# A change to a kernel

A Trainium2 kernel in raw Bass. Each change is traced through the code before it is run; then its result is given, and at the end why.

## The inputs

From the reference program:

~~~python
kernel_name = 'mk_xattn_ffn_d2_seqx_r8_4cdc60'
~~~

The reference program's inputs, by name, type and shape:

~~~text
x: float32 [2, 512, 128]
ctx_1024: float32 [2, 77, 128]
mask_Bx1x1xS2_if1: int32 [2, 1, 1, 77]
L0_xattn_Wq: float32 [128, 128]
L0_xattn_bq: float32 [128]
L0_xattn_Wk: float32 [128, 128]
L0_xattn_bk: float32 [128]
L0_xattn_Wv: float32 [128, 128]
L0_xattn_bv: float32 [128]
L0_xattn_Wo: float32 [128, 128]
L0_xattn_bo: float32 [128]
L0_ffn_rW1: float32 [64, 128]
L0_ffn_rb1: float32 [64]
L0_ffn_ln_g: float32 [64]
L0_ffn_ln_b: float32 [64]
L0_ffn_rW2: float32 [8, 64]
L0_ffn_rb2: float32 [8]
L0_ffn_qW: float32 [8, 128, 128]
L0_ffn_qb: float32 [8, 128]
L0_ffn_kW: float32 [8, 128, 128]
L0_ffn_kb: float32 [8, 128]
L0_ffn_vW: float32 [8, 128, 128]
L0_ffn_vb: float32 [8, 128]
L0_ffn_oW: float32 [8, 128, 128]
L0_ffn_ob: float32 [8, 128]
L1_xattn_W: float32 [128, 128]
L1_xattn_b: float32 [128]
L1_ffn_Wqkv: float32 [6, 128, 3072]
L1_ffn_q_scale: float32 [6, 64]
L1_ffn_k_scale: float32 [6, 64]
L1_ffn_Wo: float32 [6, 1024, 128]
L1_ffn_ln_g: float32 [6, 128]
L1_ffn_ln_b: float32 [6, 128]
L1_ffn_W1: float32 [6, 128, 682]
L1_ffn_b1: float32 [6, 682]
L1_ffn_W2: float32 [6, 341, 128]
L1_ffn_b2: float32 [6, 128]
~~~

## The kernel

This version passes the check below. Parts that the changes do not touch are left out, as marked.

~~~python
from contextlib import ExitStack
import concourse.bass as bass
from concourse import mybir
F32 = mybir.dt.float32
BF16 = mybir.dt.bfloat16
I32 = mybir.dt.int32
ALU = mybir.AluOpType
ACT = mybir.ActivationFunctionType
AX = mybir.AxisListType
B, S, E, SC = 2, 512, 128, 77
NT = B * S // 128
TB = S // 128
H, DH = 16, 8
HG = 4
NE, RH = 8, 64
DEPTH, HL, DL, W = 6, 16, 64, 32
INNER = HL * DL
HP = HL // 2
FI = 341
FC = ((0, 128), (128, 128), (256, 85))
# ... lines 21 to 24 left out
class Memory:
    def __init__(self, nc, ctx):
        self.nc, self.ctx = nc, ctx
# ... lines 28 to 39 left out
        self.PM = self.ps("PM", [128, 2, 512])
        self.PV = self.ps("PV", [128, 512])
        self.PX = self.ps("PX", [128, 512])
    def within(self, ctx):
        self.ctx = ctx
        return self
    def sb(self, name, shape, dt=F32):
        return self.ctx.enter_context(self.nc.sbuf_tensor(name, shape, dt))
    def ps(self, name, shape):
        return self.ctx.enter_context(self.nc.psum_tensor(name, shape, F32))
    def sem(self, name):
        return self.ctx.enter_context(self.nc.semaphore(name))
class Chain:
    def __init__(self, eng, sem):
        self.eng, self.sem, self.n = eng, sem, 0
# ... lines 55 to 62 left out
class Event:
    def __init__(self, sem, per, credit=0):
        self.sem, self.per, self.credit = sem, per, credit
    def at(self, layer, idx):
        return layer * self.per + (idx + 1 + self.credit)
class Norm:
    def __init__(self, m, name, src, dst, transposed=True):
        self.m, self.src, self.dst, self.transposed = m, src, dst, transposed
# ... lines 71 to 104 left out
def stage_a(nc, shared, d):
    with ExitStack() as ctx:
        m = shared.within(ctx)
        X, XNT, CTX, CTXT, PA, PM, PV, PX = m.X, m.XNT, m.CTX, m.CTXT, m.PA, m.PM, m.PV, m.PX
        WQ, WK, WV = (m.sb(n, [128, HG * 128]) for n in ("WQ", "WK", "WV"))
        WO = m.sb("WO", [128, HG, E])
        BQ, BK = m.sb("BQ", [128, HG]), m.sb("BK", [128, HG])
# ... lines 112 to 114 left out
        QT, V = m.sb("QT", [128, B, HG, S]), m.sb("V", [SC, B, HG * 128])
        KT = m.sb("KT", [128, B, HG, 4, SC])
        P = m.sb("P", [128, 2, H, SC])
# ... lines 118 to 128 left out
        mixed, mixed_out = m.sem("a_mixed"), m.sem("a_mixed_out")
        projected, added = m.sem("a_projected"), m.sem("a_added")
        NPROJ = 2 * HG + 1
        with nc.Block() as block:
# ... lines 133 to 204 left out
            def _(act):
# ... lines 206 to 212 left out
                for b in range(B):
                    for i in range(NPROJ):
                        k = b * NPROJ + i
                        act.wait_ge(prod, k + 1)
                        if i == NPROJ - 1:
                            ins = nc.scalar.activation(V[:, b, :], PA[0:SC, k % 4, :], ACT.Copy)
                        elif i % 2 == 0:
                            ins = nc.scalar.activation(QT[:, b, i // 2, :], PA[:, k % 4, :], ACT.Identity, bias=BQ[:, i // 2:i // 2 + 1])
                        else:
                            for j in range(4):
                                r = slice(32 * j, 32 * j + 32)
                                ins = nc.scalar.activation(KT[r, b, i // 2, j, :], PA[r, k % 4, 0:SC], ACT.Identity, bias=BK[r, i // 2:i // 2 + 1])
# ... lines 225 to 276 left out
def stage_b_router(nc, shared, d, GATE):
    with ExitStack() as ctx:
        m = shared.within(ctx)
        X, XNT, PA, PM, PV, PX = m.X, m.XNT, m.PA, m.PM, m.PV, m.PX
# ... lines 281 to 396 left out
KQ = TERMS * DH
# ... lines 398 to 416 left out
def use(e, g, what):
    first = isinstance(e, int) and e == 0
    last = isinstance(e, int) and e == NE - 1
    before = len(EARLY) if first else len(EARLY) - 3 + e * USES
# ... lines 421 to 423 left out
def stage_b_experts(nc, shared, d, GATE):
    with ExitStack() as ctx:
        m = shared.within(ctx)
        X, XNT, PA, PM, PV, PX = m.X, m.XNT, m.PA, m.PM, m.PV, m.PX
# ... lines 428 to 447 left out
        filled, drained = m.sem("e_filled"), m.sem("e_drained")
# ... lines 449 to 453 left out
        mixed, mixed_out = m.sem("e_mixed"), m.sem("e_mixed_out")
# ... lines 455 to 457 left out
        with nc.Block() as block:
            @block.sync
            def _(sp):
                def load(dst, name, e, signal):
# ... lines 462 to 465 left out
                def take_out(e, b):
                    k = e * B + b
                    for i in range(2):
                        sp.wait_ge(parted, k * 2 + (i + 1))
                        for part, (at, n) in enumerate(RUNS):
                            for r in range(2):
                                x = PARTS[64 * r:64 * r + 64, i]
                                src = x[:, part:part + 1, :].broadcast_to([64, n, S]) if i == 0 else x[:, 0:n, :]
# ... lines 474 to 510 left out
            def _(pool):
                gp = nc.gpsimd
                def split(e, b, first_use):
                    for i in range(2):
# ... lines 515 to 524 left out
                        pool.sem_inc(pool_passed, 1)
# ... lines 526 to 528 left out
                def split_maxima(e, g):
                    k, x = e * NG + g, NM[:, g % 2]
                    pool.wait_ge(maxed, k * 16 + 16)
                    pool.sem_inc(pool_passed, 1)
# ... lines 533 to 536 left out
                    pool.sem_inc(pool_passed, 1)
# ... lines 538 to 560 left out
            def _(pe):
                def scratch(n):
                    if not (isinstance(n, int) and n == 1):
                        pe.wait_ge(drained, n - 1)
                def proj(e, b, what, n):
# ... lines 566 to 569 left out
                    pe.matmul(PX[:, :], lhsT=w[:, 0:E], rhs=XNT[:, b * S:(b + 1) * S], start=True, stop=True).then_inc(filled, 1)
                def values(e, b, n):
# ... lines 572 to 577 left out
                    mm.then_inc(filled, 1)
                def turn4(src, n):
# ... lines 580 to 583 left out
                    mm.then_inc(filled, 1)
# ... lines 585 to 587 left out
                def out_proj(e, n, b):
# ... lines 589 to 594 left out
                    mm.then_inc(filled, 1)
                def query_major(e, g, s, rs=(0, 1)):
                    t, hp, b = s // 2, 2 * (g % HG) + 1 - s % 2, g // HG
                    if g % HG == 0 and s == 0 and 0 in rs:
                        pe.wait_ge(spread, (e * B + b) * SPREAD + SPREAD)
                    for r in rs:
# ... lines 601 to 603 left out
                        pe.matmul(PM[:, r, :], lhsT=QX[64 * r:64 * r + KQ, b, hp, t * 128:(t + 1) * 128],
                                  rhs=KX[64 * r:64 * r + KQ, b, hp, :], start=True, stop=True).then_inc(qscored, 1)
                def key_major(e, g, s):
                    f = (e * NG + g) * 8 + s
                    kt, pair, b = s // 2, s % 2, g // HG
                    hp = 2 * (g % HG) + pair
# ... lines 610 to 617 left out
                def mix(e, g, kt):
# ... lines 619 to 625 left out
                    mm.then_inc(mixed, 1)
# ... lines 627 to 683 left out
            def _(act):
                s_ = nc.scalar
                def exps(e, g, s):
                    kt, pair, k = s // 2, s % 2, (e * NG + g) * 4
                    act.wait_ge(kscored, (e * NG + g) * 8 + (s + 1))
                    if not (isinstance(k, int) and k + kt < 4):
                        act.wait_ge(mixed, k + (kt - 3))
                    s_.activation(PT[:, kt, pair * 2 * S:(pair + 1) * 2 * S], PA[:, 2 * pair:2 * pair + 2, :].rearrange("p a b -> p (a b)"),
                                  ACT.Exp, scale=SCALE).then_inc(exped, 1)
                def proj_out(e, b, what, n):
                    k = (e * B + b) * 2
                    act.wait_ge(filled, n)
# ... lines 696 to 698 left out
                    s_.activation(Q32[:, i, :], PX[:, :], ACT.Identity, bias=bias[:, :]).then_inc(drained, 1)
                def values_out(b, n):
                    act.wait_ge(filled, n)
                    s_.activation(VP[:, b, :, :, 0:DH], PX[:, :].rearrange("p (t h d) -> p t h d", t=TB, h=H), ACT.Copy).then_inc(drained, 1)
                def rows_out(e, g, n):
                    k = e * NG + g
                    act.wait_ge(filled, n)
                    if not (isinstance(k, int) and k < 2):
                        act.wait_ge(rows_in, (k - 1) * 64)
                    s_.activation(ROWS[:, g % 2, :], PX[0:12, :], ACT.Copy).then_inc(drained, 1)
                def rows_sent(g, n):
                    act.wait_ge(drained, n)
                    for j in range(4):
                        at = 64 * (j % 2) + KQ
                        act.dma_start(QX[at:at + 3, g // HG, 2 * (g % HG) + j // 2, :], ROWS[3 * j:3 * j + 3, g % 2, :]).then_inc(rows_in, 16)
                def mix_out(k, g):
                    act.wait_ge(mixed, 4 * k + 4)
                    s_.activation(AVS[:, g % 2, :], PV[:, :], ACT.Copy).then_inc(mixed_out, 1)
                def ont_out(n):
                    act.wait_ge(filled, n)
                    s_.activation(ONT[:, :], PX[:, :], ACT.Copy).then_inc(drained, 1)
# ... lines 720 to 752 left out
            def _(dve):
                v = nc.vector
                def maxima(e, g, s):
                    t, pair = s // 2, 1 - s % 2
                    for r in range(2):
                        j = 2 * pair + r
                        dve.wait_ge(qscored, (e * NG + g) * 16 + (2 * s + r + 1))
                        v.tensor_reduce(NM[:, g % 2, t, j, 0:1], PM[:, r, :], AX.X, ALU.max, negate=True).then_inc(maxed, 1)
                def normalise(e, g, n, k):
                    b, hg = g // HG, g % HG
                    dve.wait_ge(filled, n)
# ... lines 764 to 769 left out
                    v.tensor_tensor(ON[:, b, :, hg * 32:(hg + 1) * 32].rearrange("p t (j d) -> p t j d", j=4), av[:, :, :, 0:DH],
                                    bc(RSG[:, :, :], 3, [128, TB, 4, DH]), ALU.mult).then_inc(drained, 1)
                def add_out(b, n):
                    dve.wait_ge(filled, n)
                    x = X[:, b * TB:(b + 1) * TB, :]
                    v.tensor_tensor(x, x, PX[:, :].rearrange("p (t e) -> p t e", t=TB), ALU.add).then_inc(drained, 1)
                def slot(e, g, first, last):
# ... lines 777 to 779 left out
                    for s in range(8):
# ... lines 781 to 783 left out
                        elif not (last and g >= NG - 2):
# ... lines 785 to 787 left out
                        if s == 4 and g == 0:
                            v.tensor_copy(GC[:, :], GATE[:, :, bass.ds(e, 1)].rearrange("p n o -> p (n o)")).then_inc(gates, 1)
# ... lines 790 to 803 left out
def stage_c(nc, shared, d, V):
    with ExitStack() as ctx:
        m = shared.within(ctx)
        X, XNT, CTX, CTXT, PA, PM, PX = m.X, m.XNT, m.CTX, m.CTXT, m.PA, m.PM, m.PX
        WT, BIAS = m.sb("CW", [128, E]), m.sb("CBIAS", [128, E])
        P, PT, CO = m.sb("CP", [128, NT, SC]), m.sb("CPT", [SC, NT * 128]), m.sb("CO", [128, NT * 128])
        MAX, SUM, REC = m.sb("CMAX", [128, NT]), m.sb("CSUM", [128, NT]), m.sb("CREC", [128, NT])
        norm = Norm(m, "c_norm", X, m.XN)
        names = "loaded scored shifted exped weighted turned turned_out mixed mixed_out projected step"
        q = {x: m.sem("c_" + x) for x in names.split()}
        with nc.Block() as block:
# ... lines 815 to 821 stand in the diff
                sp.dma_start(BIAS[:, :], d["c_b"].partition_broadcast(128)).then_inc(q["loaded"], 16)
            @block.tensor
            def _(pe):
                norm.tensor(pe)
                for b in range(B):
                    pe.wait_ge(norm.done, b + 1)
                    for t in range(TB):
                        n = b * TB + t
                        mm = pe.matmul(PA[:, b, t * 128:t * 128 + SC], lhsT=XNT[:, n * 128:(n + 1) * 128], rhs=CTXT[:, b * SC:(b + 1) * SC],
# ... lines 831 to 833 left out
                for n in range(NT):
                    mm = turn(m, pe, PM[0:SC, n // TB, (n % TB) * 128:(n % TB + 1) * 128], P[:, n, :])
                mm.then_inc(q["turned"], 1)
                pe.wait_ge(q["turned_out"], 1)
                for b in range(B):
                    mm = pe.matmul(PA[:, 2 + b, :], lhsT=CTX[:, b, :], rhs=PT[:, b * S:(b + 1) * S], start=True, stop=True)
                mm.then_inc(q["mixed"], 1)
                pe.wait_ge(q["mixed_out"], 1)
                pe.wait_ge(q["loaded"], 32)
                for n in range(NT):
                    mm = pe.matmul(PM[:, n // TB, (n % TB) * 128:(n % TB + 1) * 128], lhsT=CO[:, n * 128:(n + 1) * 128], rhs=WT[:, :],
# ... lines 845 to 847 left out
            def _(act):
# ... lines 849 to 853 left out
                s.activation(PT[:, :].rearrange("p (b q) -> p b q", b=B), PM[0:SC, :, :], ACT.Copy).then_inc(q["turned_out"], 1)
                act.wait_ge(q["mixed"], 1)
                s.activation(CO[:, :].rearrange("p (b q) -> p b q", b=B), PA[:, 2:4, :], ACT.Copy).then_inc(q["mixed_out"], 1)
            @block.vector
            def _(dve):
# ... lines 859 to 863 left out
                dve.wait_ge(q["scored"], 1)
                chain.link(v.tensor_reduce(MAX[:, :], sc, AX.X, ALU.max))
                v.tensor_tensor(P[:, :, :], sc, bc(MAX[:, :], 2, wide), ALU.subtract).then_inc(q["shifted"], 1)
                dve.wait_ge(q["exped"], 1)
                chain.link(v.tensor_reduce(SUM[:, :], P[:, :, :], AX.X, ALU.add))
                chain.link(v.reciprocal(REC[:, :], SUM[:, :]))
                v.tensor_tensor(P[:, :, :], P[:, :, :], bc(REC[:, :], 2, wide), ALU.mult).then_inc(q["weighted"], 1)
                dve.wait_ge(q["projected"], 1)
# ... lines 872 to 877 stand in the diff
    order = []
    for k in range(NT + 5):
# ... lines 880 to 885 stand in the diff
            at = 10 * (c + 1)
            if k <= NT:
                order.append((k, at, "proj", (k, c)))
            if c == 0 and 0 <= o < NT:
                order.append((k, at + -1, "pturn", o))
            if c == 1 and 0 <= s < NT:
                order.append((k, at + 1, "exp", s))
            if c == 2 and 0 <= s < NT:
                order.append((k, at + 3, "weigh", s))
            if c in (1, 2) and 0 <= o < NT:
                order.append((k, at + 4, ("mix", "oturn")[c - 1], o))
            if c == 3 and 0 <= o < NT:
                order.append((k, at + 5, "out", o))
            for b in range(B):
# ... lines 900 to 906 stand in the diff
class Bank:
    def __init__(self, filled, drained, uses):
        self.filled, self.drained = filled, drained
        self.first, self.body, self.last = ([(back, u) for back, name, n in order for u in uses(name, n)] for order in (FIRST, BODY, LAST))
    def number(self, layer, use_):
        back = int((1, use_) in self.body)
        body = layer + back
        if isinstance(body, int) and body == 0:
            return self.first.index((back, use_)) + 1
        before = (body - 1) * len(self.body) + len(self.first)
        if isinstance(body, int) and body == DEPTH:
            return before + (self.last.index((back, use_)) + 1)
        return before + (self.body.index((back, use_)) + 1)
def stage_d(nc, shared, d, V, out):
    with ExitStack() as ctx:
        m = shared.within(ctx)
        X, Y, PA, PM, PV, PX = m.X, m.Y, m.PA, m.PM, m.PV, m.PX
        WQKV, WO = m.sb("DWQKV", [128, 3 * INNER]), m.sb("DWO", [128, HP, E])
# ... lines 925 to 927 left out
        SCL, ROT = m.sb("DSCL", [128, 4, DL]), m.sb("DROT", [128, 4, TB, DL])
        TAB = m.sb("DTAB", [128, 4, TB, DL])
        MASK = m.sb("DMASK", [128, 2, DL])
        HALF = m.sb("DHALF", [128, 8])
        XS = m.sb("DXS", [128, B, W + S])
        RAW, SQ = m.sb("DRAW", [128, 2, 512]), m.sb("DSQ", [128, 2, 512])
        R1, R2, QR = m.sb("DR1", [128, 2, 512]), m.sb("DR2", [128, 2, 512]), m.sb("DQR", [128, 4, 512])
        SS, RN = m.sb("DSS", [128, 2, 8]), m.sb("DRN", [128, 2, 8])
        QT = m.sb("DQT", [128, 2, HP, 128])
# ... lines 937 to 942 stand in the diff
        norm = Norm(m, "d_norm", X, Y, transposed=False)
        step, padded, const = m.sem("d_step"), m.sem("d_padded"), m.sem("d_const")
# ... lines 945 to 950 stand in the diff
        tables = ev("tables", 1)
        def bank(name, uses):
# ... lines 953 to 959 stand in the diff
        joined, rooted = ev("joined", 4 * NT), ev("rooted", 4 * NT)
        roped = ev("roped", 4 * NT, 2)
        turned, turned_out = ev("turned", 4 * NT, 4), ev("turned_out", 4 * NT, 1)
        scored, masked, maxed = ev("scored", NT), ev("masked", NT, 1), ev("maxed", NT)
        shifted, exped, wsum, wrec = (ev(x, NT) for x in ("shifted", "exped", "wsum", "wrec"))
        pturned, pturned_out, mixed, weighted = (ev(x, 2 * NT) for x in ("pturned", "pturned_out", "mixed", "weighted"))
        oturned, ot_out = ev("oturned", 2 * NT, 4), ev("ot_out", 2 * NT, 2)
        added = ev("added", NT)
        xs = bank("xs", lambda name, n: [(name, n)] if name in ("shift", "f1a") else [])
        xl_made, xlt_out = ev("xl_made", B), ev("xlt_out", B)
        stat, aggr, lifted, fstd = ev("stat", B), ev("aggr", B), ev("lifted", B), ev("fstd", B)
        y_half, y_done = ev("y_half", B), ev("y_done", B, B)
        with nc.Block() as block:
            @block.sync
            def _(sp):
                def early(i):
                    sp.dma_start(WQKV[:, :], d["WqkvR"][i].rearrange("o p n -> (o p) n")).then_inc(w_in, 16)
                    sp.dma_start(SCL[:, :, :], d["scales"][i].broadcast_to([128, 4, DL])).then_inc(s_in, 16)
                flat = lambda x: x.rearrange("o p n -> (o p) n")
                def output(i):
                    sp.dma_start(WO[:, :, :].rearrange("p h e -> p (h e)"), flat(d["WoR"][i])).then_inc(o_in, 16)
                def late(i):
                    for dst, src in ((W1[:, :], flat(d["W1"][i])), (W2[:, :, :].rearrange("p c e -> p (c e)"), flat(d["W2R"][i])),
                                     (COLS[:, :], flat(d["cols"][i])), (B2[:, :], d["b2R"][i].broadcast_to([128, E]))):
# ... lines 984 to 1001 stand in the diff
            @block.gpsimd
            def _(pool):
                g = nc.gpsimd
                g.memset(HALF[:, :], -0.5).then_inc(padded, 1)
                g.memset(XS[:, :, :], 0.0).then_inc(padded, 1)
                g.memset(KT[:, :, :, 0:W], 0.0).then_inc(padded, 1)
                pool.wait_ge(padded, 3)
                pool.wait_ge(const, 32)
                pool.sem_inc(roped.sem, roped.credit)
                def piece(layer, name, n):
                    if name == "shift" and n == 0:
                        pool.wait_ge(s_in, layer * 16 + 16)
                        pool.wait_ge(rotated.sem, rotated.at(layer, -1))
                        pool.sem_inc(pool_passed, 1)
                        for i in range(4):
                            ins = g.tensor_tensor(TAB[:, i, :, :], ROT[:, i, :, :], bc(SCL[:, i, :], 1, [128, TB, DL]), ALU.mult)
                        ins.then_inc(tables.sem, 1)
                    elif name == "proj" and n[0] < NT:
                        k = 4 * n[0] + n[1]
                        r1, r2, rn = (x[:, k % 2, :] for x in (R1, R2, RN))
                        qr = QR[:, k % 4, :]
                        pool.wait_ge(rotated.sem, rotated.at(layer, k))
                        pool.wait_ge(turned.sem, turned.at(layer, k - 4))
                        g.tensor_tensor(qr, r1, r2, ALU.add).then_inc(joined.sem, 1)
                        pool.wait_ge(floored.sem, floored.at(layer, k))
                        g.tensor_tensor(rn, rn, HALF[:, 0:8], ALU.pow).then_inc(rooted.sem, 1)
                        pool.wait_ge(joined.sem, joined.at(layer, k))
                        pool.wait_ge(rooted.sem, rooted.at(layer, k))
                        g.tensor_tensor(qr.rearrange("p (h e) -> p h e", h=8), qr.rearrange("p (h e) -> p h e", h=8),
                                        bc(rn, 2, [128, 8, DL]), ALU.mult).then_inc(roped.sem, 1)
                    elif name == "f1b":
                        pool.wait_ge(lifted.sem, lifted.at(layer, n))
                        g.tensor_tensor(m.RSTD[:, 0:TB], m.STD[:, 0:TB], HALF[:, 0:TB], ALU.pow).then_inc(fstd.sem, 1)
                for back, name, n in FIRST:
                    piece(0, name, n)
                with pool.Fori(1, DEPTH) as layer:
                    for back, name, n in BODY:
                        piece(layer - back, name, n)
                for back, name, n in LAST:
                    piece(DEPTH - back, name, n)
            @block.tensor
            def _(pe):
                for e in (turned, oturned):
                    pe.sem_inc(e.sem, e.credit)
                pe.wait_ge(padded, 3)
                def piece(layer, name, n):
                    def wait(e, idx):
                        pe.wait_ge(e.sem, e.at(layer, idx))
                    def free(bank_, use_):
                        number = bank_.number(layer, use_)
                        if not (isinstance(number, int) and number == 1):
                            pe.wait_ge(bank_.drained, number - 1)
                    def proj(n, c):
                        b, t = divmod(n, TB)
                        wv = WQKV[:, 2 * INNER:].rearrange("p (h r e) -> p r h e", r=2, e=DL)
                        k = 4 * n + c
                        if n < NT:
                            if t == 0 and c == 0:
                                pe.wait_ge(xs.drained, xs.number(layer, ("shift", b)))
                            if k == 0:
                                pe.wait_ge(w_in, layer * 16 + 16)
                            free(pm0, ("qk", k))
                            pe.matmul(PM[:, 0, :], lhsT=XS[:, b, W + t * 128:W + (t + 1) * 128], rhs=WQKV[:, c * 512:(c + 1) * 512],
                                      start=True, stop=True).then_inc(pm0.filled, 1)
                        if n:
                            wait(roped, k - 4)
                            wait(turned_out, k - 5)
# ... lines 1069 to 1081 stand in the diff
                        wait(masked, n - 1)
                        pe.sem_inc(pe_passed, 1)
                        for hp in range(HP):
                            for w in range(4):
                                for par in range(2):
                                    r = slice(64 * par, 64 * par + 64)
                                    mm = pe.matmul(PA[32 * w:32 * w + 32, par, hp * DL:(hp + 1) * DL],
                                                   lhsT=QT[r, n % 2, hp, w * W:(w + 1) * W],
                                                   rhs=KT[r, b, hp, t * 128 + w * W:t * 128 + (w + 2) * W], start=True, stop=True)
                        mm.then_inc(scored.sem, 1)
                    def pturn(n):
                        wait(exped, n)
                        for q in range(2):
                            wait(ot_out, 2 * (n - 1) + q)
                            for i in range(4):
                                hp = 4 * q + i
                                src = P[:, n % 2, 2 * hp:2 * hp + 2, :].rearrange("p h k -> p (h k)")
                                mm = turn(m, pe, PA[:, 2 + q, i * 128:(i + 1) * 128], src)
# ... lines 1100 to 1111 stand in the diff
                        for q in range(2):
                            wait(weighted, 2 * n + q)
                            for i in range(4):
                                hp = 4 * q + i
                                src = P[:, n % 2, 2 * hp:2 * hp + 2, :].rearrange("p h k -> p (h k)")
                                mm = turn(m, pe, PA[:, 2 + q, i * 128:(i + 1) * 128], src)
                            mm.then_inc(oturned.sem, 1)
                    def out_proj(n):
# ... lines 1120 to 1122 left out
                        free(pv, ("out", n))
                        for hp in range(HP):
                            mm = pe.matmul(PV[:, 0:E], lhsT=OT[:, hp, :], rhs=WO[:, hp, :], start=hp == 0, stop=hp == HP - 1)
                        mm.then_inc(pv.filled, 1)
                    def turn_batch(what, b, src):
                        free(pv, (what, b))
                        for t in range(TB):
                            mm = turn(m, pe, PV[:, t * 128:(t + 1) * 128], src(t))
                        mm.then_inc(pv.filled, 1)
                    if name == "shift":
                        wait(y_done, n - B)
                        turn_batch(name, n, lambda t: Y[:, n * TB + t, :])
                    elif name == "proj":
                        proj(*n)
                    elif name == "score":
                        score(n)
                    elif name == "pturn":
                        pturn(n)
                    elif name == "mix":
                        mix(n)
                    elif name == "oturn":
# ... lines 1144 to 1149 left out
                    elif name == "f1b":
                        pe.wait_ge(xs.drained, xs.number(layer, ("f1a", n)))
# ... lines 1152 to 1155 left out
                    elif name == "f3":
                        c = n % 3
                        at, k = FC[c]
# ... lines 1159 to 1162 left out
                        pe.matmul(PM[0:k, 0, :], lhsT=W1[:, FI + at:FI + at + k], rhs=XLT[:, :], start=True, stop=True).then_inc(pm0.filled, 1)
                        free(pm1, ("a", n))
                        pe.matmul(PM[0:k, 1, :], lhsT=W1[:, at:at + k], rhs=XLT[:, :], start=True, stop=True).then_inc(pm1.filled, 1)
                    elif name == "f4":
                        pe.wait_ge(pm1.drained, pm1.number(layer, ("a", 3 * n + 2)))
# ... lines 1168 to 1172 left out
                        mm.then_inc(pv.filled, 1)
# ... lines 1174 to 1181 left out
            def _(act):
                s = nc.scalar
                norm.scalar(act)
                for e in (turned_out, ot_out):
                    act.sem_inc(e.sem, e.credit)
                act.wait_ge(padded, 3)
                def piece(layer, name, n):
                    def wait(e, idx):
                        act.wait_ge(e.sem, e.at(layer, idx))
                    def drained(bank_, use_):
                        act.wait_ge(bank_.drained, bank_.number(layer, use_))
                    def shift(b):
                        act.wait_ge(pv.filled, pv.number(layer, (name, b)))
                        s.activation(XS[0:64, b, W:W + S], PV[0:64, :], ACT.Copy).then_inc(xs.filled, 1)
                        s.activation(XS[64:128, b, W + 1:W + S], PV[64:128, 0:S - 1], ACT.Copy).then_inc(pv.drained, 1)
                        drained(pv, (name, b))
                        s.sem_inc(xs.drained, 1)
                    if name == "shift":
                        shift(n)
                    elif name == "proj":
                        n, c = n
                        k = 4 * n + c
                        if n < NT:
                            act.wait_ge(pm0.filled, pm0.number(layer, ("qk", k)))
                            wait(rotated, k - 2)
                            s.activation(RAW[:, k % 2, :], PM[:, 0, :], ACT.Copy).then_inc(pm0.drained, 1)
                        if n:
                            wait(turned, k - 4)
                            hp, nb, tb = (c % 2) * 4, (n - 1) // TB, (n - 1) % TB
                            dst = QT[:, (n - 1) % 2, hp:hp + 4, :] if c < 2 else KT[:, nb, hp:hp + 4, W + tb * 128:W + (tb + 1) * 128]
                            s.activation(dst, PX[:, :].rearrange("p (h q) -> p h q", h=4), ACT.Copy).then_inc(turned_out.sem, 1)
                        if n < NT:
# ... lines 1214 to 1224 stand in the diff
                    elif name == "pturn":
                        for q in range(2):
                            wait(pturned, 2 * n + q)
                            s.activation(PT[:, 4 * q:4 * q + 4, :], PA[:, 2 + q, :].rearrange("p (h q) -> p h q", h=4), ACT.Copy).then_inc(pturned_out.sem, 1)
                    elif name == "oturn":
                        for q in range(2):
                            wait(oturned, 2 * n + q)
                            s.activation(OT[:, 4 * q:4 * q + 4, :], PA[:, 2 + q, :].rearrange("p (h q) -> p h q", h=4), ACT.Copy).then_inc(ot_out.sem, 1)
                    elif name == "f1a":
                        shift(n)
                    elif name == "f2":
                        act.wait_ge(r_in, layer * 64 + 64)
                        act.wait_ge(pv.filled, pv.number(layer, (name, n)))
                        s.activation(XLT[:, :], PV[:, :], ACT.Identity, bias=COLS[:, 1:2], scale=COLS[:, 0:1]).then_inc(pv.drained, 1)
                        drained(pv, (name, n))
                        s.sem_inc(xlt_out.sem, 1)
                    elif name == "f3":
                        k = FC[n % 3][1]
                        act.wait_ge(pm0.filled, pm0.number(layer, ("gate", n)))
                        if n >= 2:
                            drained(pm1, ("a", n - 2))
                        s.activation(GE[0:k, n % 2, :], PM[0:k, 0, :], ACT.Gelu, bias=COLS[0:k, 5 + n % 3:6 + n % 3]).then_inc(pm0.drained, 1)
                for back, name, n in FIRST:
                    piece(0, name, n)
                with act.Fori(1, DEPTH) as layer:
                    for back, name, n in BODY:
                        piece(layer - back, name, n)
                for back, name, n in LAST:
                    piece(DEPTH - back, name, n)
            @block.vector
            def _(dve):
# ... lines 1256 to 1260 left out
                for e in (summed, rotated, masked, y_done):
                    dve.sem_inc(e.sem, e.credit)
                def piece(layer, name, n):
                    def wait(e, idx):
                        dve.wait_ge(e.sem, e.at(layer, idx))
                    def stands(bank_, use_):
                        dve.wait_ge(bank_.filled, bank_.number(layer, use_))
                    def drained(bank_, use_):
                        dve.wait_ge(bank_.drained, bank_.number(layer, use_))
                    if name == "proj" and n[0] < NT:
# ... lines 1271 to 1275 left out
                        if k == 0:
                            wait(tables, 0)
                        dve.wait_ge(pm0.drained, pm0.number(layer, ("qk", k)))
                        wait(roped, k - 2)
                        v.tensor_tensor(r1, x, bc(tab[:, 0], 1, [128, 8, DL]), ALU.mult).then_inc(step, 1)
# ... lines 1281 to 1286 left out
                    elif name == "score":
# ... lines 1288 to 1290 left out
                        v.tensor_tensor(p.rearrange("p (h r) k -> p r h k", r=2), PA[:, 0:2, :].rearrange("p r (h k) -> p r h k", h=HP),
                                        bc(bc(MASK[:, int(t > 0), :], 1, [128, HP, DL]), 1, [128, 2, HP, DL]), ALU.add).then_inc(masked.sem, 1)
# ... lines 1293 to 1295 left out
                        v.tensor_tensor(p, p, bc(MAX[:, n % 2, :], 2, [128, HL, DL]), ALU.subtract).then_inc(shifted.sem, 1)
# ... lines 1297 to 1301 left out
                    elif name == "mix":
                        wait(wrec, n)
                        for q in range(2):
                            h = slice(8 * q, 8 * q + 8)
                            wait(mixed, 2 * n + q)
                            v.tensor_tensor(P[:, n % 2, h, :], PA[:, 2 + q, :].rearrange("p (h e) -> p h e", h=8),
                                            bc(REC[:, n % 2, h], 2, [128, 8, DL]), ALU.mult).then_inc(weighted.sem, 1)
                    elif name == "out":
                        stands(pv, (name, n))
                        v.tensor_tensor(Y[:, n, :], Y[:, n, :], PV[:, 0:E], ALU.add).then_inc(pv.drained, 1)
                        drained(pv, (name, n))
                        dve.sem_inc(added.sem, 1)
                    elif name == "f1b":
                        stands(pv, (name, n))
                        for t in range(TB):
                            ins = v.bn_stats(m.ST[:, t, :], PV[:, t * 128:(t + 1) * 128])
                        ins.then_inc(stat.sem, 1)
                        wait(stat, n)
                        dve.sem_inc(dve_passed, 1)
                        for t in range(TB):
                            ins = v.bn_aggr(m.MV[:, t, :], m.ST[:, t, :])
                        ins.then_inc(aggr.sem, 1)
# ... lines 1324 to 1326 left out
                        for t in range(TB):
                            ins = v.tensor_scalar(XL[:, t, :], PV[:, t * 128:(t + 1) * 128], m.MV[:, t, 0:1], m.RSTD[:, t:t + 1],
                                                  ALU.subtract, ALU.mult)
                        ins.then_inc(pv.drained, 1)
                        drained(pv, (name, n))
                        dve.sem_inc(xl_made.sem, 1)
                    elif name == "f3":
# ... lines 1334 to 1336 left out
                        stands(pm1, ("a", n))
                        drained(pm0, ("gate", n))
                        v.scalar_tensor_tensor(U[0:k, c, :], PM[0:k, 1, :], COLS[0:k, 2 + c:3 + c], GE[0:k, n % 2, :],
                                               ALU.add, ALU.mult).then_inc(pm1.drained, 1)
                    elif name == "f4":
# ... lines 1342 to 1344 left out
                        stands(pv, (name, n))
                        v.tensor_tensor(y, y, PV[:, :].rearrange("p (t e) -> p t e", t=TB), ALU.add).then_inc(pv.drained, 1)
                        drained(pv, (name, n))
                        dve.sem_inc(y_done.sem, 1)
                for back, name, n in FIRST:
                    piece(0, name, n)
                with dve.Fori(1, DEPTH) as layer:
                    for back, name, n in BODY:
                        piece(layer - back, name, n)
                for back, name, n in LAST:
                    piece(DEPTH - back, name, n)
                for n in range(NT):
                    v.tensor_tensor(m.XN[:, n, :], X[:, n, :], Y[:, n, :], ALU.add).then_inc(finished, 1)
def build(nc, d, out):
    with ExitStack() as ctx:
        shared = Memory(nc, ctx)
        GATE = shared.sb("GATE", [128, NT, NE])
# ... lines 1362 to 1368 stand in the diff
    f = np.float32
    half = np.arange(0, DL, 2, dtype=f)
    inv_freq = (f(1.0) / f(10000.0) ** (half / f(DL))).astype(f)
    pos = np.arange(S, dtype=f)
    freqs = pos[:, None] * inv_freq[None, :]
    freqs = np.concatenate([freqs, freqs], -1)
    base = ((half + f(0.4 * DL)) / f(1.4 * DL)).astype(f)
    power = ((pos - S // 2) / (W // 2)).astype(f)
    scale = base[None, :] ** power[:, None]
    scale = np.concatenate([scale, scale], -1)
    sign = np.where(np.arange(DL) < DL // 2, -1, 1).astype(f)
    cos, sin = np.cos(freqs), np.sin(freqs) * sign
    rot = np.stack([cos * scale, sin * scale, cos / scale, sin / scale]).astype(f)
    rot = rot.reshape(4, TB, 128, DL).transpose(2, 0, 1, 3)
    i, j = np.arange(W)[:, None], np.arange(2 * W)[None, :]
    seen = (j - W <= i) & (j >= i)
# ... lines 1385 to 1387 left out
    first[0:W, 0:W] = NEG
# ... lines 1389 to 1433 left out
    for i, (at, k) in enumerate(FC):
# ... lines 1435 to 1447 left out
~~~

## The check

Each version is built for the chip and then run in the instruction-level simulator with its race detector on. The run must end, and the outputs must be finite and agree with the reference within bounds. A version can fail by a data race, a semaphore race, a deadlock, NaN or inf, wrong values, a read of memory that it has not written, or a refusal by the build. The simulator fills memory that was never written with NaN and refuses most reads of bytes that still belong to an earlier tile.

## Change 1, to the kernel above

~~~diff
--- before.py
+++ after.py
@@ -815,7 +815,7 @@
             @block.gpsimd
             def _(pool):
                 for par in range(2):
-                    nc.gpsimd.memset(V[64 * par:64 * par + 64, :, :, :, 1 - par, :], 0.0)
+                    nc.gpsimd.memset(V[64 * par:64 * par + 64, :, :, 1 - par, :, :], 0.0)
             @block.sync
             def _(sp):
                 sp.dma_start(WT[:, :], d["c_WT"]).then_inc(q["loaded"], 16)
@@ -872,6 +872,7 @@
                 chain.link(v.tensor_tensor(X[:, :, :], X[:, :, :], PM[:, :, :].rearrange("p b (t e) -> p (b t) e", t=TB), ALU.add))
                 dve.wait_ge(q["loaded"], 32)
                 chain.link(v.tensor_tensor(X[:, :, :], X[:, :, :], bc(BIAS[:, :], 1, [128, NT, E]), ALU.add))
+PERIOD = NT + 1
 def layer_order():
     forward = {(0, 0): [("f1a", None)], (0, 1): [("f1b", None)], (1, 0): [("f2", None)],
                (1, 1): [("f3", 0)], (1, 2): [("f3", 1), ("f3", 2)], (1, 3): [("f4", None)]}
@@ -880,6 +881,13 @@
         s, o = k - 2, k - 3
         if 0 <= s < NT:
             order.append((k, 0, "score", s))
+        if k < NT:
+            order.append((k, 38, "vout", k))
+        if 1 <= k <= NT:
+            order.append((k, 5, "vin", k - 1))
+        for at, load, when in ((-5, "early", PERIOD), (46, "output", NT + 2), (48, "late", NT + 4)):
+            if k == when:
+                order.append((k, at, load, None))
         if k in (0, TB):
             order.append((k, 1, "shift", k // TB))
         for c in range(4):
@@ -900,7 +908,6 @@
                 for name, x in forward.get((k - TB * (b + 1) - 3, c), []):
                     order.append((k, at + (1 if name in ("f1a", "f2") else 6), name, b if x is None else 3 * b + x))
     return order
-PERIOD = NT + 1
 FIRST = [(0, name, n) for k, at, name, n in layer_order() if k < PERIOD]
 LAST = [(1, name, n) for k, at, name, n in layer_order() if k >= PERIOD]
 BODY = [(k // PERIOD, name, n) for k, at, name, n in sorted(layer_order(), key=lambda x: (x[0] % PERIOD, x[1], -x[0]))]
@@ -937,6 +944,8 @@
         KT = m.sb("DKT", [128, B, HP, W + S])
         P = m.sb("DP", [128, 2, HL, DL])
         MAX, SUM, REC = (m.sb(n, [128, 2, HL]) for n in ("DMAX", "DSUM", "DREC"))
+        VT = m.sb("DVT", [128, 2, 2, 512])
+        vpark = nc.dram_tensor("d_vpark", (B, W + S, 2, HP * DL), F32, kind="Internal").ap()
         PT, OT = m.sb("DPT", [128, HP, 128]), m.sb("DOT", [128, HP, 128])
         XL, XLT = m.XN[:, 0:TB, :], m.XN[:, TB:NT, :].rearrange("p t e -> p (t e)")
         GE, U = m.XNT[:, :].rearrange("p (i n) -> p i n", i=2), m.sb("DU", [128, 3, S])
@@ -945,6 +954,7 @@
         w_in, s_in = m.sem("d_w_in"), m.sem("d_s_in")
         o_in, r_in = m.sem("d_o_in"), m.sem("d_r_in")
         finished, stored = m.sem("d_finished"), m.sem("d_stored")
+        zeroed, vparked, vloaded = m.sem("d_zeroed"), m.sem("d_vparked"), m.sem("d_vloaded")
         pe_passed, pool_passed, dve_passed = m.sem("d_pe_passed"), m.sem("d_pool_passed"), m.sem("d_dve_passed")
         def ev(name, per, credit=0):
             return Event(m.sem("d_" + name), per, credit)
@@ -953,7 +963,7 @@
             return Bank(m.sem(f"d_{name}_filled"), m.sem(f"d_{name}_drained"), uses)
         pv = bank("pv", lambda name, n: [(name, n)] if name in ("shift", "out", "f1a", "f1b", "f2", "f4") else [])
         pm0 = bank("pm0", lambda name, n: [("qk", 4 * n[0] + n[1])] if name == "proj" and n[0] < NT else [("gate", n)] if name == "f3" else [])
-        pm1 = bank("pm1", lambda name, n: [("v", 4 * n[0] + n[1])] if name == "proj" and n[0] < NT else [("a", n)] if name == "f3" else [])
+        pm1 = bank("pm1", lambda name, n: [("v", 2 * n[0] + n[1] // 2)] if name == "proj" and n[0] < NT and n[1] % 2 == 0 else [("a", n)] if name == "f3" else [])
         squared = ev("squared", 4 * NT)
         summed, rotated = ev("summed", 4 * NT, 2), ev("rotated", 4 * NT, 2)
         floored = ev("floored", 4 * NT)
@@ -984,18 +994,55 @@
                         sp.dma_start(dst, src).then_inc(r_in, 16)
                 sp.dma_start(ROT[:, :, :, :], d["rot"]).then_inc(const, 16)
                 sp.dma_start(MASK[:, :, :], d["band"]).then_inc(const, 16)
+                def vout(layer, n):
+                    b, t = divmod(n, TB)
+                    sp.wait_ge(pm1.drained, pm1.number(layer, ("v", 2 * n + 1)))
+                    if not (isinstance(layer, int) and layer == 0):
+                        sp.wait_ge(vloaded, 64 * (layer * NT + n))
+                    sp.dma_start(vpark[b, W + t * 128:W + (t + 1) * 128, :, :].rearrange("p r e -> p (r e)"),
+                                 VT[:, n % 2, :, :].rearrange("p r e -> p (r e)")).then_inc(vparked, 16)
+                def vin(layer, n):
+                    b, t = divmod(n, TB)
+                    sp.wait_ge(vparked, 16 * (layer * NT + n + 1))
+                    if not (isinstance(layer, int) and layer == 0 and n < 3):
+                        sp.wait_ge(mixed.sem, mixed.at(layer, 2 * (n - 3 if n >= 3 else -1 - (n + 1) % 3) + 1))
+                    for par in range(2):
+                        for half in range(2):
+                            at = t * 128 + W * half
+                            dst = V[64 * par + W * half:64 * par + W * half + W, n % 3, :, par, :, :].rearrange("p w h e -> p w (h e)")
+                            src = vpark[b, at:at + 4 * W, par, :].rearrange("(w j) e -> j w e", j=W)
+                            sp.dma_start(dst, src).then_inc(vloaded, 16)
+                def piece(layer, name, n, last):
+                    nxt = slice(1, 2) if isinstance(layer, int) else bass.ds(layer + 1, 1)
+                    if name == "vout":
+                        vout(layer, n)
+                    elif name == "vin":
+                        vin(layer, n)
+                    elif name == "early" and not last:
+                        sp.wait_ge(pm1.filled, pm1.number(layer, ("v", 2 * NT - 1)))
+                        sp.wait_ge(tables.sem, tables.at(layer, 0))
+                        early(nxt)
+                    elif name == "output" and not last:
+                        sp.wait_ge(pv.filled, pv.number(layer, ("out", NT - 1)))
+                        output(nxt)
+                    elif name == "late" and not last:
+                        sp.wait_ge(y_done.sem, y_done.at(layer, B - 1))
+                        late(nxt)
                 early(slice(0, 1))
                 output(slice(0, 1))
                 late(slice(0, 1))
+                sp.wait_ge(padded, 3)
+                for b in range(B):
+                    sp.dma_start(vpark[b, 0:W, :, :].rearrange("j r (q e) -> (j r q) e", e=HP * W),
+                                 KT[:, b, :, 0:W]).then_inc(zeroed, 16)
+                sp.wait_ge(zeroed, 32)
+                for back, name, n in FIRST:
+                    piece(0, name, n, False)
                 with sp.Fori(1, DEPTH) as layer:
-                    nxt = bass.ds(layer, 1)
-                    sp.wait_ge(pm1.filled, pm1.number(layer - 1, ("v", 4 * NT - 1)))
-                    sp.wait_ge(tables.sem, tables.at(layer, -1))
-                    early(nxt)
-                    sp.wait_ge(pv.filled, pv.number(layer - 1, ("out", NT - 1)))
-                    output(nxt)
-                    sp.wait_ge(y_done.sem, y_done.at(layer, -1))
-                    late(nxt)
+                    for back, name, n in BODY:
+                        piece(layer - back, name, n, False)
+                for back, name, n in LAST:
+                    piece(DEPTH - back, name, n, True)
                 sp.wait_ge(finished, NT)
                 sp.dma_start(out.rearrange("b (t p) e -> p (b t) e", p=128), m.XN[:, :, :]).then_inc(stored, 16)
                 sp.wait_ge(stored, 16)
@@ -1069,13 +1116,11 @@
                             for i in range(4):
                                 mm = turn(m, pe, PX[:, i * 128:(i + 1) * 128], QR[:, k % 4, i * 128:(i + 1) * 128])
                             mm.then_inc(turned.sem, 1)
-                        if n < NT:
-                            free(pm1, ("v", k))
+                        if n < NT and c % 2 == 0:
+                            free(pm1, ("v", 2 * n + c // 2))
                             pe.sem_inc(pe_passed, 1)
-                            keys = XS[:, b, k % 16 * W:(k % 16 + 2) * W]
-                            for par in range(2):
-                                mm = pe.matmul(PM[64 * par:64 * par + 64, 1, :], lhsT=keys, rhs=wv[:, par], start=True, stop=True)
-                            mm.then_inc(pm1.filled, 1)
+                            pe.matmul(PM[:, 1, :], lhsT=XS[:, b, W + t * 128:W + (t + 1) * 128], rhs=wv[:, c // 2],
+                                      start=True, stop=True).then_inc(pm1.filled, 1)
                     def score(n):
                         b, t = divmod(n, TB)
                         wait(turned_out, 4 * n + 3)
@@ -1100,12 +1145,12 @@
                             mm.then_inc(pturned.sem, 1)
                     def mix(n):
                         wait(pturned_out, 2 * n + 1)
-                        pe.wait_ge(pm1.drained, pm1.number(layer, ("v", 4 * n + 3)))
+                        pe.wait_ge(vloaded, 64 * (layer * NT + n + 1))
                         pe.sem_inc(pe_passed, 1)
                         for hp in range(HP):
                             for w in range(4):
                                 mm = pe.matmul(PA[32 * w:32 * w + 32, 2 + hp // 4, hp % 4 * 128:(hp % 4 + 1) * 128], lhsT=PT[:, hp, w * W:(w + 1) * W],
-                                               rhs=V[:, n % 4, w, hp].rearrange("p r e -> p (r e)"), start=True, stop=True)
+                                               rhs=V[:, n % 3, w, :, hp, :], start=True, stop=True)
                             if hp % 4 == 3:
                                 mm.then_inc(mixed.sem, 1)
                     def oturn(n):
@@ -1214,11 +1259,11 @@
                             drained(pm0, ("qk", k))
                             wait(summed, k - 2)
                             s.activation(SQ[:, k % 2, :], RAW[:, k % 2, :], ACT.Square).then_inc(squared.sem, 1)
-                            act.wait_ge(pm1.filled, pm1.number(layer, ("v", k)))
-                            for par in range(2):
-                                r = slice(64 * par, 64 * par + 64)
-                                ins = s.activation(V[r, n % 4, c, :, par, :], PM[r, 1, :].rearrange("p (h e) -> p h e", h=HP), ACT.Copy)
-                            ins.then_inc(pm1.drained, 1)
+                            if c % 2 == 0:
+                                act.wait_ge(pm1.filled, pm1.number(layer, ("v", 2 * n + c // 2)))
+                                if c == 0 and not (isinstance(layer, int) and layer == 0 and n < 2):
+                                    act.wait_ge(vparked, 16 * (layer * NT + n - 1))
+                                s.activation(VT[:, n % 2, c // 2, :], PM[:, 1, :], ACT.Copy).then_inc(pm1.drained, 1)
                     elif name == "exp":
                         wait(shifted, n)
                         s.activation(P[:, n % 2], P[:, n % 2], ACT.Exp, scale=QK_SCALE).then_inc(exped.sem, 1)
@@ -1362,7 +1407,7 @@
         stage_a(nc, shared, d)
         stage_b_router(nc, shared, d, GATE)
         stage_b_experts(nc, shared, d, GATE)
-        V = shared.within(ctx).sb("DV", [128, 4, 4, HP, 2, DL])
+        V = shared.within(ctx).sb("DV", [128, 3, 4, 2, HP, DL])
         stage_c(nc, shared, d, V)
         stage_d(nc, shared, d, V, out)
 def constants(np):
~~~

### Trace

1. Hunks in order.
   - Stage C memset: zeroes parity 1-par on the new axis order of V.
   - `PERIOD` moves up, and `layer_order` gains vout, vin, early, output and late entries.
   - New SBUF VT [128,2,2,512], DRAM `vpark`, and semaphores zeroed, vparked, vloaded.
   - pm1 numbering: two "v" uses per tile instead of four.
   - SP: vout, vin and the weight loads become pieces in FIRST, BODY and LAST.
   - PE: one V matmul at c=0 and c=2; mix waits on `vloaded` and reads slot n%3.
   - ACT: drains PM bank 1 to VT.
   - V becomes [128,3,4,2,HP,DL].

2. Space. V falls from 65536 to 49152 bytes per partition and VT adds 8192, so the total shrinks.

3. Does parked V land where mix expects it? The old V held, at partition 64*par+j and window w, padded key t*128+32w+j. vout writes token t*128+p to `vpark` row W+t*128+p. vin's `at = t*128 + W*half` with "(w j) e -> j w e" puts row t*128+32*half+32w+j on partition 64*par+32*half+j. The largest row end is 384+32+128=544=W+S. The mapping agrees and stays in bounds. Unwritten parities were zeroed by the stage C memset. mix's rhs gives r, then e, as 128 columns. The V matmul's rhs `wv[:, c // 2]` has the same three-dimensional form as the passing `wv[:, par]`.

4. Who writes `vpark` rows 0..31? The `zeroed` DMAs copy KT[:, b, :, 0:W]: 128x256 elements into 32*2*2=128 rows of 256. Counts match, and `padded` 3 covers the memset. The source is [128,8,32] and the destination [128,256]. Whether the builder accepts equal counts with different ranks is not shown.

5. SP order. In BODY the sort places vin(n-1) at 5 and vout(n) at 38. At layer 1, n=0, vout waits vloaded >= 512, which is all of layer 0's reads. For n=3 it waits 64*11. Thus vin(n-1) is complete before vout(n), and vin(n) waits for vout(n). Counts are exact there.

6. In FIRST the list is unsorted (`return order`), so at k=1 the append order is vout(1), then vin(0). vin(0) waits vparked >= 16 with vout(0) and vout(1) possibly both in flight. Likewise mix(0) waits vloaded >= 64 while vin(1) may be in flight, because layer 0 skips the vloaded wait. The Trainium skill's DMA page says two in-flight DMAs on one semaphore can satisfy such a wait early, and that one queue does not order completion. This is a possible semaphore race in layer 0; whether the detector splits a DMA's 16 is not shown by the code.

7. V slot reuse. For n>=3, vin waits for mix(n-3), the same slot. For n=0 the index is 2*(-2)+1=-3, tile 6, slot 0: correct. For n=1 it is -1-2=-3, tile 5, while slot 1 was last read by tile 7. For n=2 it is tile 7, while slot 2 was last read by tile 5. Is tile 7's read before vin(1) otherwise ordered? mix(7) has k=10, body position (1,24). vin(1) needs vout(1), which needs ACT's drain of v3, whose matmul is proj(1,2) at (1,30), later on PE. The Trainium skill's tensor engine page states that MATMULs complete in program order, so `pm1.filled` for v3 implies mix(7) is finished. The swapped index is covered.

8. VT reuse. ACT at n=2, c=0 waits vparked >= 16, meaning vout(0). Middle trip n=5 in layer 1: 16*(8+4)=192, through vout(3), the same slot. In BODY vin(3) has already forced that count before vout(4) is issued. Layer 0 keeps the ambiguity of step 6.

9. Deadlock. SP slot k needs PE through proj(k,2). PE's mix(k-3) in that slot needs vin(k-3), issued at SP slot k-2. vin(7) at k=8 waits for mix(4) at k=7. No cycle appears. LAST issues no loads and no vout.

10. Weight reload. `early` sits at k=9, at=-5, first in each BODY pass, with layer-1. It runs
    `sp.wait_ge(pm1.filled, pm1.number(layer, ("v", 2 * NT - 1)))`, a wait on tables, and then the DMA into all of WQKV. Is v15 the last reader of WQKV? v15 has n=7 and c=2, since 2*7+2//2=15. In proj the qk matmul comes first, then turns, then v, for each c. After v15 PE still runs proj(7,3):
    `rhs=WQKV[:, c * 512:(c + 1) * 512]`
    with c=3, reading columns 1536..2047, as qk31. The removed code waited for v31, which was issued in proj(7,3) after qk31, so its fill covered that read. The new number lost it.

11. Does another SP wait cover qk31? The preceding SP piece in FIRST is vin(7): vparked 128 follows from v15's drain, and mixed index 9 is mix(4), at c=1 of k=7 before v15. vout(7) waits for the drain of v15. `tables.at(layer, 0)` belongs to the start of the layer. vout has only drained v15, and `pm0` is not waited on by SP. PE's qk31 itself first waits `free(pm0, ("qk",31))`, so it can start well after v15 fills. Nothing orders qk31's read before the DMA write of columns 1536..2047. The same holds for every transition, layer 0 to 1 through 4 to 5.

12. Remaining loads. `output` waits for out(7), the last WO reader, at pv.filled. `late` waits for y_done of batch 1, after the last f4. SCL is covered by tables. These close.

13. Forecast. The certain missing edge is qk31's read of WQKV against `early`, on every schedule. The shared DMA semaphores in layer 0 come earlier in time but depend on how completion is modelled; the rank mismatch in the zeroing DMA is a smaller risk. A data race on WQKV is expected.

Verdict before the run: it fails with a data race (chance of passing: 8 in 100).

### Result

The version failed with a semaphore race.

~~~text
SemaphoreRace: SP (I-7423) waits for semaphore $202 d_vparked >= 16, which can be met by SP (I-7419) (incremented it to 16) and also by SP (I-7421) (incremented it to 32): on hardware the wait may pass after either.
~~~

## Trying a fix

Step 6 found this: SP's `d_vparked >= 16` is vin(0), and the increments to 16 and 32 are vout(0) and vout(1). The repair must serialise both counts, `vloaded` too, from layer 0 on. The qk31 read from steps 10 and 11 also needs its edge back.

~~~diff
--- before.py
+++ after.py
@@ -882,8 +882,8 @@
         if 0 <= s < NT:
             order.append((k, 0, "score", s))
+        if 1 <= k <= NT:
+            order.append((k, 5, "vin", k - 1))
         if k < NT:
             order.append((k, 38, "vout", k))
-        if 1 <= k <= NT:
-            order.append((k, 5, "vin", k - 1))
         for at, load, when in ((-5, "early", PERIOD), (46, "output", NT + 2), (48, "late", NT + 4)):
             if k == when:
@@ -998,5 +998,5 @@
                     b, t = divmod(n, TB)
                     sp.wait_ge(pm1.drained, pm1.number(layer, ("v", 2 * n + 1)))
-                    if not (isinstance(layer, int) and layer == 0):
+                    if not (isinstance(layer, int) and layer == 0 and n == 0):
                         sp.wait_ge(vloaded, 64 * (layer * NT + n))
                     sp.dma_start(vpark[b, W + t * 128:W + (t + 1) * 128, :, :].rearrange("p r e -> p (r e)"),
@@ -1020,5 +1020,5 @@
                         vin(layer, n)
                     elif name == "early" and not last:
-                        sp.wait_ge(pm1.filled, pm1.number(layer, ("v", 2 * NT - 1)))
+                        sp.wait_ge(pm0.filled, pm0.number(layer, ("qk", 4 * NT - 1)))
                         sp.wait_ge(tables.sem, tables.at(layer, 0))
                         early(nxt)
~~~

With vin(n-1) ahead of vout(n), each `vparked` wait ends before the next parking DMA is issued. The added layer 0 wait of 64*n is met by vin(n-1), already issued, so each `vloaded` group finishes before the next. The `pm0` wait covers qk31 and, by PE order, v15. No space changes. The main risks are the index order of step 7, which relies on PE order, and a fault in left-out lines. Chance of passing: 83 in 100.

The patched version passed the check.

The pass confirms the three edits together. None of them was tested alone, and the patched version was not run on a chip. The patch cures the fault. One sentence of the try is too wide: ACT's `vparked` wait before it refills VT may still stand when the next parking DMA is issued. It is safe because SP issues vout(n-1) only after vin(n-2) has waited for vout(n-2), so the later increment is ordered after those that ACT's wait counts. The parking and all five weight reloads stay. In layer 0, vout(n) can no longer overlap vin(n-1)'s loads. One place to mend remains: `-1 - (n + 1) % 3` still picks tile 5 for n=1 and tile 7 for n=2, as step 7 shows, and PE order covers it.

## Why change 1 failed

The deciding rule is in the message: a wait must not be one that either increment can meet. A later increment is safe if it is ordered after the wait, or after the increments that the wait counted; vout(1)'s was ordered after neither. Before the change V had no DMA count at all, because ACT copied it from PSUM and PE waited for `pm1.drained`.

For WQKV, a DMA that overwrites a tile has to wait for a signal that follows its last read. The fill of v31 was such a signal.

A chip could be harmed (not run). The Trainium skill's DMA page says that two DMAs in flight on one semaphore can fill a count early and that a shared queue does not order completion. vin(0) could then read `vpark` rows that vout(0) has not finished writing.

The trace in hindsight. Step 6 found the place. The error is in how it was weighed. It left open "whether the detector splits a DMA's 16", but no split is needed: vout(1)'s whole increment of 16 can meet a wait for 16. Step 13 then ranked the fault below the WQKV race, though it stands in straight-line FIRST code, ahead of the first `early` reload at the start of BODY.

The WQKV race in steps 10 and 11 is a real second fault by the printed code, but no run reported it. The patched version no longer has it.

Step 6's other suspicion, mix(0) waiting for `vloaded` 64 with vin(1) possibly in flight, also holds by the printed lines and was not reported by a run. In the patched version vout(1) waits for vin(0)'s 64 before vin(1) can be issued.

The run settled step 4's open question about ranks: the build accepted that DMA.

To carry over. When DMAs that share a semaphore are scheduled from a list, write out the issue order actually emitted for the unsorted prologue as well as the sorted body, and check for each counted wait that the next DMA on that semaphore is issued only after the wait has passed, or after the increments that it counts have all arrived.
